# A change to a kernel

A Trainium2 kernel in raw Bass. Each change is traced through the code before it is run; then its result is given, and at the end why.

## The inputs

From the reference program:

~~~python
kernel_name = 'mk_seq_postln_d2_jaxref_r8_8f329f'
~~~

The reference program's inputs, by name, type and shape:

~~~text
L0_attn_x: float32 [2, 1024, 256]
L0_attn_w_qkv: float32 [256, 768]
L0_attn_w_out: float32 [256, 256]
L0_attn_ln_scale: float32 [16]
L0_attn_ln_bias: float32 [16]
L0_ffn_gate_w: float32 [2, 256]
L0_ffn_w_gate: float32 [2, 1024, 256]
L0_ffn_w_up: float32 [2, 1024, 256]
L0_ffn_w_down: float32 [2, 256, 1024]
L1_attn_Wq: float32 [256, 256]
L1_attn_bq: float32 [256]
L1_attn_Wk: float32 [256, 256]
L1_attn_bk: float32 [256]
L1_attn_Wv: float32 [256, 256]
L1_attn_bv: float32 [256]
L1_attn_Wo: float32 [256, 256]
L1_attn_bo: float32 [256]
L1_ffn_gate_w: float32 [256, 32]
L1_ffn_wg: float32 [32, 256, 96]
L1_ffn_wu: float32 [32, 256, 96]
L1_ffn_wd: float32 [32, 96, 256]
L1_ffn_sg: float32 [256, 192]
L1_ffn_su: float32 [256, 192]
L1_ffn_sd: float32 [192, 256]
~~~

## The kernel

This version passes the check below. Parts that the changes do not touch are left out, as marked.

~~~python
from contextlib import ExitStack
from itertools import count, zip_longest
import numpy as np
import concourse.bass as bass
from concourse import mybir
F32 = mybir.dt.float32
F32R = mybir.dt.float32r
BF16 = mybir.dt.bfloat16
ALU = mybir.AluOpType
ACT = mybir.ActivationFunctionType
X_AXIS = mybir.AxisListType.X
XY_AXES = mybir.AxisListType.XY
P = 128
BATCH, SEQ, CH = 2, 1024, 256
TILES = SEQ // P
HALF = TILES // 2
ALL_TILES = BATCH * TILES
KB = CH // P
BANK = 512
QCH = 512
# ... lines 21 to 33 left out
    def by(self, *name):
        self.sent += self.step
        assert self.at[name] == self.sent, name
        return self.sem
# ... lines 38 to 40 left out
    def wait_ge(self, signal, *name):
        value = signal.at[name]
        if self.reached.get(signal.sem, 0) < value:
            self.eng.wait_ge(signal.sem, value)
            self.reached[signal.sem] = value
class Ring:
    def __init__(self, n):
        self.free, self.at, self.n = [()] * n, 0, n
    def take(self):
        slot = self.at
        self.at = (self.at + 1) % self.n
        return slot, self.free[slot]
    def give(self, slot, *events):
        self.free[slot] = events
class Attention:
    def __init__(self, layer, heads, softmax, buf):
        self.layer, self.heads, self.softmax = layer, heads, softmax
        self.d = d = CH // heads
        self.rows = 32 if softmax else 64
        self.group = P // self.rows
        self.groups = heads // self.group
# ... lines 62 to 67 stand in the diff
        self.wo_lo = buf("wo_lo", [P, KB, CH], F32R)
        self.cos = buf("cos", [P, TILES, 2, d])
        self.sin = buf("sin", [P, TILES, 2, d])
        self.qk = buf("qk", [P, TILES, 2, CH])
        self.v = buf("v", [P, TILES, self.v_row])
        self.xt = buf("xt", [P, 2 * KB * SEQ], F32R)
        self.xt_hi = self.xt[:, 0:KB * SEQ].rearrange("p (k n) -> p k n", k=KB)
        self.xt_lo = self.xt[:, KB * SEQ:].rearrange("p (k n) -> p k n", k=KB)
        self.q_rows = buf("q_rows", [P, 2, TILES * P], F32R)
        self.k_rows = buf("k_rows", [P, 1, TILES * P], F32R)
# ... lines 78 to 85 stand in the diff
        else:
            self.qk_scale = buf("qk_scale", [P, d])
            self.qk_bias = buf("qk_bias", [P, d])
            self.mom = self.o_cols[:, 1, 0:ROTATING * 8 * heads].rearrange("p (u m g) -> p u m g", u=ROTATING, m=4)
# ... lines 90 to 95 left out
    def pieces(self, rows, slot):
        return rows[:, slot, :].rearrange("p (t h f) -> p t h f", t=TILES, h=self.group)
class Experts:
    def __init__(self, layer, groups, n_experts, buf):
# ... lines 100 to 105 stand in the diff
                      for n in ("gate", "up", "down")}
        self.silu = buf("silu", [P, 2, 512])
        self.hid = buf("hid", [P, 2, 512])
        self.hid_hi = buf("hid_hi", [P, 2, 512], F32R)
        self.hid_lo = buf("hid_lo", [P, 2, 512], F32R)
# ... lines 111 to 114 left out
        self.logits_t = buf("logits_t", [E, T])
        self.tot = buf("tot", [P, ALL_TILES])
        if E == 2:
            self.top = buf("top", [P, ALL_TILES])
# ... lines 119 to 124 stand in the diff
            self.rest = buf("rest", [P, ALL_TILES, E + 8 - TOP_K])
            self.comb = buf("comb", [P, ALL_TILES, E])
            self.comb_rows = buf("comb_rows", [P, ALL_TILES, P], F32R)
# ... lines 128 to 131 left out
    def weights(self, name, n, j, k, slot):
        f0, width, tiles, kind = self.groups[n]
        at = k * width * tiles + j * width
        return tuple(p[:, slot, at:at + width] for p in self.parts[name])
OUT = 6 * BANK
ROUTER_BANKS = (2 * BANK, 5 * BANK)
# ... lines 138 to 157 left out
    rows, slot = (A.q_rows, slot) if which == 0 else (A.k_rows, 0)
# ... lines 159 to 163 left out
def products(pe, dst, lhs, rhs, last=True):
# ... lines 165 to 168 left out
        inst = pe.matmul(dst, a, c, start=i == 0, stop=last and i == len(terms) - 1)
# ... lines 170 to 172 left out
def build_program(nc, ins, out):
    ctx = ExitStack()
    with ctx:
        def sb(name, shape, dt=F32, stack=ctx):
            return stack.enter_context(nc.sbuf_tensor(name, shape, dt))
        def signal(name, engine, step=1):
            return Signal(ctx.enter_context(nc.semaphore(name)), engine, step)
        psum = ctx.enter_context(nc.psum_tensor("psum", [P, 8 * BANK], F32))
        def pair_of_banks(slot, n=1024):
# ... lines 182 to 194 left out
        pick = sb("pick", [2, 2])
# ... lines 196 to 209 left out
        loaded = {}
        def loading(name):
            if name not in loaded:
                loaded[name] = signal(f"loaded_{name}", "DMA", DMA)
            return loaded[name].event()
        weights_loaded = signal("weights_loaded", "DMA", DMA)
        stored = signal("stored", "DMA", DMA)
        turned = signal("turned", "PE")
# ... lines 218 to 221 left out
        hidden = signal("hidden", "PE")
        downed = signal("downed", "PE")
        act_cut = signal("act_cut", "ACT")
        act_copied = signal("act_copied", "ACT")
        act_zeroed = signal("act_zeroed", "ACT")
# ... lines 227 to 236 left out
        added = signal("added", "DVE")
        normed = signal("normed", "DVE")
        routed = signal("routed", "DVE")
        multiplied = signal("multiplied", "DVE")
        pool_set = signal("pool_set", "POOL")
        pool_cut = signal("pool_cut", "POOL")
# ... lines 243 to 245 left out
        def walk(work_of):
            latest = {}
            def do(unit, **what):
                if unit in work_of:
                    work_of[unit](**what)
            def mark(sig, *name):
                latest[sig.engine] = sig.event(*name)
                return latest[sig.engine]
# ... lines 254 to 259 left out
            x_ready = [()] * (ALL_TILES // 4)
# ... lines 261 to 270 left out
            def plan_norm(g):
                ready = x_ready[g]
                names = [("ln", g, next(norm_count), i) for i in range(5)]
                def moments():
                    mark(normed, *names[0])
                    mark(normed, *names[1])
                    mark(normed, *names[2])
                    do("norm_moments", g=g, names=names, ready=ready)
                def root():
                    mark(rooted, *names[2])
                    do("norm_root", g=g, names=names)
                def scale():
                    mark(normed, *names[3])
# ... lines 284 to 290 stand in the diff
                cos_in, sin_in = loading(f"cos{L}"), loading(f"sin{L}")
                mark(act_cut, "w", L)
                w_ready = mark(dve_cut, "w", L)
# ... lines 294 to 304 left out
                if L == 0:
                    for name in ("bias0", "bias1", "pick"):
                        loading(name)
                    for i in range(7):
                        done = mark(pool_set, "bias", i)
# ... lines 310 to 315 stand in the diff
                if A.softmax:
                    pairs.n, pairs.at = 2, 0
                    for slot, free in enumerate((pairs.free[2], pairs.free[2], (*o_free[0], *o_free[1]))):
# ... lines 319 to 324 left out
                def x_to_channels(b, c, free):
                    cols = slice(c * 512, (c + 1) * 512)
                    return plan_to_channels(("x", L, b, c), [x[:, b * TILES + 4 * c + i, :] for i in range(4)],
                                            A.xt_hi[:, :, cols], A.xt_lo[:, :, cols], x_ready[2 * b + c], free)
                for b in range(BATCH):
                    before = before_next if b else start
# ... lines 331 to 486 left out
                    def weights(quad, c, step, maxima=((), ())):
# ... lines 488 to 490 left out
                        for h0 in (0, 2):
# ... lines 492 to 510 left out
                            do("scores", A=A, b=b, quad=quad, c=c, step=step, h0=h0, p_slot=p_slot, p_free=p_free,
                               slot=slot, slot_free=slot_free, q_slot=q_slot, k_slot=k_slot,
                               rows_ready=(*q_ready, *k_ready), qk_done=tuple(qk_done), on_pool=on_pool,
                               before=before, maxima=max_places(*units[0]) if units else None)
# ... lines 515 to 520 left out
                        if keys[0][0] >= 4 * c and poly:
# ... lines 522 to 524 left out
                            ready = [masked]
# ... lines 526 to 528 left out
                    def normalize(quad, t0=0, t1=TILES):
# ... lines 530 to 532 left out
                        pair, pair_free = pairs.take()
                        gone = mark(turned, "o", L, b, quad, t0)
                        if t1 == TILES:
                            oc_ring.give(oc, gone)
                        mark(normalized, L, b, quad, t0, "reciprocal")
# ... lines 538 to 544 stand in the diff
                        cols = slice(c * 512, (c + 1) * 512)
                        out_turned[c] = plan_to_channels(("ao", L, b, c), [A.ao[:, 4 * c + i, :] for i in range(4)],
                                                         A.xt_hi[:, :, cols], A.xt_lo[:, :, cols], (ready,),
# ... lines 548 to 646 left out
            def plan_experts(F, start):
# ... lines 648 to 653 left out
                def weight_parts(n):
# ... lines 655 to 660 left out
                    def cut(i, name, low):
# ... lines 662 to 666 left out
                        do("cut_weights", F=F, n=n, i=i, name=name, low=low, slot=box["slot"],
                           waits=(box["in"], *box["free"], *start))
# ... lines 669 to 673 left out
                for c in range(4):
                    cols = slice(c * 512, (c + 1) * 512)
                    xt_done.append(plan_to_channels(("fx", L, c), [x[:, 4 * c + i, :] for i in range(4)],
                                                    F.xt_hi[:, :, cols], F.xt_lo[:, :, cols], x_ready[c], start))
                banks = Ring(2)
                pairs.n, pairs.at = 3, 0
                all_pairs = tuple(e for free in (*pairs.free, *singles.free) for e in free)
# ... lines 681 to 694 stand in the diff
                        mark(hidden, L, "logits", c)
                        done = mark(act_copied, L, "logits", c)
                        do("logits", F=F, c=c, free=read[c % 2], xt_done=xt_done[c], gw_ready=gw_ready, start=start)
# ... lines 698 to 701 left out
                    do("turn_logits", F=F, waits=(*read[0], *read[1]), start=start)
                    yield
                def routing_two():
                    yield from logits_parts()
                    for i in range(2):
# ... lines 707 to 715 stand in the diff
                    mark(routed, L, "plus one")
                    mark(routed, L, "score")
                    do("route_score", F=F)
# ... lines 719 to 736 left out
                    free = (*banks.free[0], *banks.free[1])
                    for c in range(4):
                        mark(turned, "comb", L, c)
                        done = mark(act_copied, L, "comb", c)
# ... lines 741 to 747 stand in the diff
                    first, last = j == 0, j == tiles - 1
                    done = mark(downed, L, n, c, j)
                    bufs.give(slot, done)
                    scaled = kind[0] == "scaled"
# ... lines 752 to 768 stand in the diff
                        work += weight_parts(n + 1)
                    for c in range(4):
                        for j in range(tiles):
                            slot, free = banks.take()
# ... lines 773 to 784 left out
                            do("expert_tile", F=F, n=n, c=c, j=j, slot=slot, free=free, b_slot=b_slot, b_free=b_free,
                               w_slot=w_state[n, "gate"][0], w_ready=(w_state[n, "gate"][1], w_state[n, "up"][1]),
                               xt_done=xt_done[c], start=start, is_routed=is_routed, comb_done=tuple(comb_done),
                               picks_ready=tuple(picks_ready))
# ... lines 789 to 800 left out
                while pending:
                    down(*pending.pop())
                while work:
                    work.pop(0)()
# ... lines 805 to 819 stand in the diff
                stored.event(c)
        def scored_view(A, c, step, h0, p_slot, slot):
            w = key_steps(c)[step][1]
# ... lines 823 to 827 left out
        def _(sync):
            q = Queue(sync)
            def load(name, dst, src):
                sync.dma_start(dst, src).then_inc(loaded[name].by(), DMA)
# ... lines 832 to 860 left out
            def router_setup(F, start):
                for e in start:
                    q.wait_ge(*e)
                load(f"gw{F.layer}", F.gw[:], ins[f"router{F.layer}"].rearrange("(k p) n -> p k n", p=P))
# ... lines 865 to 871 stand in the diff
                L = F.layer
                for e in free:
# ... lines 874 to 887 left out
            walk(dict(begin=begin, attention_setup=attention_setup, bias_setup=bias_setup, router_setup=router_setup,
                     picks_setup=picks_setup, bring_weights=bring_weights, store=store))
            q.wait_ge(stored, ALL_TILES // 4 - 1)
        @block.tensor
        def _(pe):
            q = Queue(pe)
            scored_max = [None]
            def transposes(dst, tiles):
                for i, tile in enumerate(tiles):
                    inst = pe.transpose(dst[:, i * P:(i + 1) * P], tile, ident[:])
                return inst
# ... lines 899 to 1020 left out
            def project_out(A, b, c, slot, slot_free, turned_out, wo_ready, **_):
# ... lines 1022 to 1026 left out
                for i in range(4):
                    dst = psum[:, base + i * CH:base + (i + 1) * CH]
                    tk = slice((4 * c + i) * P, (4 * c + i + 1) * P)
                    inst = products(pe, dst, [(A.xt_hi[:, k, tk], A.xt_lo[:, k, tk]) for k in range(KB)],
                                    [(A.wo_hi[:, k, :], A.wo_lo[:, k, :]) for k in range(KB)], last=not A.softmax)
                    if A.softmax:
                        inst = pe.matmul(dst, ones[:], bias_rows[:, 3 * CH:4 * CH], start=False, stop=True)
                inst.then_inc(projected.by(A.layer, b, "out", c), 1)
            def logits(F, c, free, xt_done, gw_ready, **_):
                cols = slice(c * 512, (c + 1) * 512)
                base = ROUTER_BANKS[c % 2]
# ... lines 1038 to 1041 left out
                products(pe, psum[0:F.n, base:base + 512], [(F.gw_hi[:, k, :], F.gw_lo[:, k, :]) for k in range(KB)],
                         [(F.xt_hi[:, k, cols], F.xt_lo[:, k, cols]) for k in range(KB)]
                         ).then_inc(hidden.by(F.layer, "logits", c), 1)
            def turn_logits(F, waits, **_):
                E = F.n
                for e in waits:
                    q.wait_ge(*e)
                for t in range(ALL_TILES):
                    base = ROUTER_BANKS[0] + t * E
                    inst = pe.transpose(psum[:, base:base + E], F.logits_t[:, t * P:(t + 1) * P], ident[0:E, 0:E])
# ... lines 1052 to 1062 stand in the diff
                base = slot * 3 * BANK
                halves = [(F.xt_hi[:, k, cols], F.xt_lo[:, k, cols]) for k in range(KB)]
                q.wait_ge(*xt_done)
                for e in free:
                    q.wait_ge(*e)
                for i, name in enumerate(("gate", "up")):
                    q.wait_ge(*w_ready[i])
                    products(pe, psum[0:width, base + i * BANK:base + (i + 1) * BANK],
                             [F.weights(name, n, j, k, w_slot) for k in range(KB)], halves
                             ).then_inc(hidden.by(F.layer, n, c, j, name), 1)
                if is_routed:
                    for e in (*comb_done, *picks_ready):
                        q.wait_ge(*e)
                    pe.matmul(psum[0:width, base + 2 * BANK:base + 3 * BANK],
                              F.pick_f[:, f0 + j * width:f0 + (j + 1) * width], F.comb_t[:, cols], start=True, stop=True
                              ).then_inc(hidden.by(F.layer, n, c, j, "mix"), 1)
            def down(F, n, c, j, slot, w_slot, w_ready, first, last, out_free, **_):
                width = F.groups[n][1]
                w_hi, w_lo = (p[0:width, w_slot, j * CH:(j + 1) * CH] for p in F.parts["down"])
# ... lines 1082 to 1097 stand in the diff
            def copy(dst, src):
                return act.activation(dst, src, ACT.Copy)
            def attention_setup(A, start, **_):
                L = A.layer
                q.wait_ge(loaded[f"wqkv{L}"])
                for e in start:
                    q.wait_ge(*e)
                copy(A.w_hi[:, :, :].rearrange("p k n -> p (k n)"), stage[:, 0:KB * 3 * CH]
                     ).then_inc(act_cut.by("w", L), 1)
            def to_channels(name, hi, free, slot, **_):
                q.wait_ge(turned, *name)
                for e in free:
                    q.wait_ge(*e)
                copy(hi, pair_of_banks(slot).rearrange("p (k n) -> p k n", k=KB)).then_inc(act_cut.by(*name), 1)
            def project(A, b, t, slot, before, **_):
                base = slot * 1024
# ... lines 1114 to 1162 left out
            def weigh(A, b, quad, c, step, closes, oc, oc_free, **_):
# ... lines 1164 to 1168 left out
                bank = A.out_bank(c)
                copy(A.o_cols[:, oc, c * QCH:(c + 1) * QCH], psum[:, bank:bank + QCH]
                     ).then_inc(act_copied.by("o", A.layer, b, quad, c), 1)
            def norm_root(g, names):
                t0, t1 = 4 * g, 4 * g + 4
                q.wait_ge(normed, *names[2])
                act.activation(ln_sd[:, t0:t1], ln_sd[:, t0:t1], ACT.Sqrt).then_inc(rooted.by(*names[2]), 1)
# ... lines 1176 to 1182 stand in the diff
                               ACT.Copy, scale=0.0).then_inc(act_zeroed.by("pick", F.layer), 1)
            def logits(F, c, start, **_):
                base = ROUTER_BANKS[c % 2]
                q.wait_ge(hidden, F.layer, "logits", c)
                for e in start:
                    q.wait_ge(*e)
                copy(F.logits_t[:, c * 512:(c + 1) * 512], psum[0:F.n, base:base + 512]
                     ).then_inc(act_copied.by(F.layer, "logits", c), 1)
            def route_two(F):
                q.wait_ge(routed, F.layer, "before exp", 1)
                act.activation(F.prob[:], F.prob[:], ACT.Exp).then_inc(exped.by(F.layer, "router"), 1)
            def route_score(F):
                q.wait_ge(routed, F.layer, "logits")
                act.activation(F.logits[:], F.logits[:], ACT.Exp, scale=-1.0).then_inc(exped.by(F.layer, "router"), 1)
# ... lines 1197 to 1204 stand in the diff
                q.wait_ge(hidden, F.layer, n, c, j, "gate")
                for e in (*b_free, *start):
                    q.wait_ge(*e)
                act.activation(F.silu[0:width, b_slot, :], psum[0:width, base:base + BANK], ACT.Silu
                               ).then_inc(silued.by(F.layer, n, c, j), 1)
                q.wait_ge(multiplied, F.layer, n, c, j)
                copy(F.hid_hi[0:width, b_slot, :], F.hid[0:width, b_slot, :]).then_inc(act_cut.by(F.layer, n, c, j), 1)
# ... lines 1212 to 1218 stand in the diff
            def begin():
                q.wait_ge(*ident_in)
                dve.tensor_copy(ident_bf[:], ident[:])
                q.wait_ge(*later_in)
                dve.tensor_copy(later_bf[:], later[:]).then_inc(dve_set.by("masks"), 1)
            def attention_setup(A, start, **_):
                L = A.layer
                q.wait_ge(act_cut, "w", L)
# ... lines 1227 to 1233 left out
            def to_channels(name, hi, lo, slot, **_):
                q.wait_ge(act_cut, *name)
                dve.tensor_tensor(lo, pair_of_banks(slot).rearrange("p (k n) -> p k n", k=KB), hi.bitcast(F32),
                                  ALU.subtract).then_inc(dve_cut.by(*name), 1)
# ... lines 1238 to 1357 left out
            def project_out(A, b, c, slot, x_before, **_):
                g = 2 * b + c
                xs = x[:, 4 * g:4 * g + 4, :].rearrange("p t n -> p (t n)")
# ... lines 1361 to 1364 left out
            def norm_moments(g, names, ready):
# ... lines 1366 to 1368 left out
                for t in range(t0, t1):
                    inst = dve.bn_stats(ln_stats[:, t, :], x[:, t, :])
                inst.then_inc(normed.by(*names[0]), 1)
                q.wait_ge(normed, *names[0])
                for t in range(t0, t1):
                    inst = dve.bn_aggr(ln_mean_var[:, t, :], ln_stats[:, t, :])
                inst.then_inc(normed.by(*names[1]), 1)
# ... lines 1376 to 1378 left out
            def norm_scale(g, names):
# ... lines 1380 to 1383 left out
                for t in range(t0, t1):
                    inst = dve.tensor_scalar(x[:, t, :], x[:, t, :], ln_mean_var[:, t, 0:1], ln_rstd[:, t:t + 1],
# ... lines 1386 to 1391 stand in the diff
                dve.memset(F.comb_rows[:].bitcast(F32), 0.0).then_inc(dve_set.by("comb", F.layer), 1)
            def turn_logits(F, start, **_):
                E = F.n
                q.wait_ge(turned, F.layer, "logits")
                for e in start:
                    q.wait_ge(*e)
                dve.tensor_copy(F.logits[:], psum[:, ROUTER_BANKS[0]:ROUTER_BANKS[0] + ALL_TILES * E].rearrange(
                    "p (t n) -> p t n", n=E)).then_inc(routed.by(F.layer, "logits"), 1)
            def route_two(F):
                L, E = F.layer, F.n
                wide = [P, ALL_TILES, E]
                q.wait_ge(routed, L, "logits")
                dve.tensor_tensor(F.top[:], F.logits[:, :, 0], F.logits[:, :, 1], ALU.max
                                  ).then_inc(routed.by(L, "before exp", 0), 1)
                q.wait_ge(routed, L, "before exp", 0)
                dve.tensor_tensor(F.prob[:], F.logits[:], F.top[:].unsqueeze(2).to_broadcast(wide), ALU.subtract
                                  ).then_inc(routed.by(L, "before exp", 1), 1)
                q.wait_ge(exped, L, "router")
                dve.tensor_tensor(F.tot[:], F.prob[:, :, 0], F.prob[:, :, 1], ALU.add
                                  ).then_inc(routed.by(L, "after exp", 0), 1)
                q.wait_ge(routed, L, "after exp", 0)
                dve.reciprocal(F.tot[:], F.tot[:]).then_inc(routed.by(L, "after exp", 1), 1)
                q.wait_ge(routed, L, "after exp", 1)
                dve.tensor_tensor(F.prob[:], F.prob[:], F.tot[:].unsqueeze(2).to_broadcast(wide), ALU.mult
                                  ).then_inc(routed.by(L, "after exp", 2), 1)
                q.wait_ge(routed, L, "after exp", 2)
                dve.tensor_tensor(F.is_top[:, :, 0], F.prob[:, :, 0], F.prob[:, :, 1], ALU.is_ge
                                  ).then_inc(routed.by(L, "after exp", 3), 1)
                dve.tensor_tensor(F.is_top[:, :, 1], F.prob[:, :, 1], F.prob[:, :, 0], ALU.is_gt
                                  ).then_inc(routed.by(L, "after exp", 4), 1)
# ... lines 1422 to 1427 stand in the diff
                dve.tensor_scalar(F.logits[:], F.logits[:], 1.0, None, ALU.add).then_inc(routed.by(L, "plus one"), 1)
                q.wait_ge(routed, L, "plus one")
                q.wait_ge(dve_set, "score", L)
                dve.reciprocal(F.score[:, :, 0:F.n], F.logits[:]).then_inc(routed.by(L, "score"), 1)
            def route_best(F, half):
                q.wait_ge(routed, F.layer, "score")
                for t in range(half * 8, half * 8 + 8):
                    inst = dve.max(F.best[:, t, :], F.score[:, t, 0:F.n])
                inst.then_inc(routed.by(F.layer, "best", half), 1)
            def route_rest(F, half):
# ... lines 1438 to 1442 left out
                for t in range(half * 8, half * 8 + 8):
                    inst = dve.match_replace(F.rest[:, t, :], F.best[:, t, :], F.score[:, t, :], -2.0)
                inst.then_inc(routed.by(L, "rest", half), 1)
            def route_pick(F):
                L, E = F.layer, F.n
                sc = F.score[:, :, 0:E]
                q.wait_ge(routed, L, "rest", 1)
                dve.tensor_tensor(F.comb[:], F.rest[:, :, 0:E], sc, ALU.not_equal).then_inc(routed.by(L, "pick", 0), 1)
                q.wait_ge(routed, L, "pick", 0)
                dve.tensor_tensor(F.comb[:], F.comb[:], sc, ALU.mult).then_inc(routed.by(L, "pick", 1), 1)
                q.wait_ge(routed, L, "pick", 1)
                dve.tensor_reduce(F.tot[:], F.comb[:], X_AXIS, ALU.add).then_inc(routed.by(L, "pick", 2), 1)
            def route_share(F):
                L, E = F.layer, F.n
                wide = [P, ALL_TILES, E]
                q.wait_ge(routed, L, "pick", 2)
                dve.tensor_scalar(F.tot[:], F.tot[:], 1e-20, None, ALU.add).then_inc(routed.by(L, "share", 0), 1)
# ... lines 1460 to 1462 left out
                dve.tensor_tensor(F.comb[:], F.comb[:], F.tot[:].unsqueeze(2).to_broadcast(wide), ALU.mult
                                  ).then_inc(routed.by(L, "share", 2), 1)
                q.wait_ge(routed, L, "share", 2)
                q.wait_ge(dve_set, "comb", L)
                dve.tensor_copy(F.comb_rows[:, :, 0:E], F.comb[:]).then_inc(routed.by(L, "share", 3), 1)
                q.wait_ge(routed, L, "share", 3)
                dve.tensor_tensor(F.comb_rows[:, :, E:2 * E], F.comb[:], F.comb_rows[:, :, 0:E].bitcast(F32),
                                  ALU.subtract).then_inc(routed.by(L, "share", 4), 1)
            def expert_tile(F, n, c, j, slot, b_slot, b_free, is_routed, **_):
                L, width = F.layer, F.groups[n][1]
                base = slot * 3 * BANK
                silu = F.silu[0:width, b_slot, :]
                q.wait_ge(silued, L, n, c, j)
                if is_routed:
                    q.wait_ge(hidden, L, n, c, j, "mix")
# ... lines 1478 to 1480 left out
                q.wait_ge(hidden, L, n, c, j, "up")
                for e in b_free:
# ... lines 1483 to 1512 stand in the diff
            def copy(dst, src):
                return copy_on_pool(pool, dst, src)
            def attention_setup(A, start, **_):
# ... lines 1516 to 1523 left out
                q.wait_ge(loaded[f"wo{L}"])
                copy(hi, src).then_inc(pool_cut.by("wo hi", L), 1)
                q.wait_ge(pool_cut, "wo hi", L)
                pool.tensor_tensor(A.wo_lo[:, :, :].rearrange("p k n -> p (k n)"), src, hi.bitcast(F32), ALU.subtract
                                   ).then_inc(pool_cut.by("wo", L), 1)
            def bias_setup():
                def step(i, inst):
                    inst.then_inc(pool_set.by("bias", i), 1)
# ... lines 1532 to 1618 left out
                rows, cols = (width, tiles * CH) if name == "down" else (P, KB * width * tiles)
# ... lines 1620 to 1629 left out
            def expert_tile(F, n, c, j, b_slot, **_):
                width = F.groups[n][1]
# ... lines 1632 to 1645 left out
def constants(n_experts, expert_width):
# ... lines 1647 to 1655 left out
    i = np.arange(P)
    return {
        "ident": np.eye(P, dtype=f32),
# ... lines 1659 to 1665 stand in the diff
    import concourse.bacc as bacc
    from concourse.bass_utils import run_bass_kernel_spmd
    a = {k: np.asarray(v) for k, v in inputs.items()}
    width = a["L1_ffn_wd"].shape[0] * a["L1_ffn_wd"].shape[1]
# ... lines 1670 to 1689 left out
    feeds, ins = {}, {}
# ... lines 1691 to 1693 left out
        ins[name] = nc.dram_tensor(f"in_{name}", value.shape, mybir.dt.from_np(value.dtype),
                                   kind="ExternalInput").ap()
# ... lines 1696 to 1699 left out
~~~

## The check

Each version is built for the chip and then run in the instruction-level simulator with its race detector on. The run must end, and the outputs must be finite and agree with the reference within bounds. A version can fail by a data race, a semaphore race, a deadlock, NaN or inf, wrong values, a read of memory that it has not written, or a refusal by the build. The simulator fills memory that was never written with NaN and refuses most reads of bytes that still belong to an earlier tile.

## Change 1, to the kernel above

~~~diff
--- before.py
+++ after.py
@@ -62,6 +62,8 @@
         self.quads = heads // 4
         self.groups_per_quad = 4 // self.group
         self.v_row = heads * (d + 1) + 32
+        self.o_cols = buf("o_cols", [P, 2, SEQ])
+        self.ao = buf("ao", [P, TILES, CH])
         self.w_hi = buf("wqkv_hi", [P, KB, 3 * CH], F32R)
         self.w_lo = buf("wqkv_lo", [P, KB, 3 * CH], F32R)
         self.wo_hi = buf("wo_hi", [P, KB, CH], F32R)
@@ -78,8 +80,6 @@
         self.qt = buf("qt", [P, 4, SEQ], F32R)
         self.kt = buf("kt", [P, 4, SEQ], F32R)
         self.probs = buf("probs", [P, WEIGHTS_AHEAD + 3, 4, QCH])
-        self.o_cols = buf("o_cols", [P, 2, SEQ])
-        self.ao = buf("ao", [P, TILES, CH])
         self.o_rcp = buf("o_rcp", [P, 2, TILES, 4])
         if softmax:
             self.neg_max = buf("neg_max", [P, 2, 2, TILES, 4])
@@ -100,6 +100,7 @@
         self.layer, self.groups, self.n = layer, groups, n_experts
         T = BATCH * SEQ
         E = n_experts
+        self.ysum = buf("ysum", [P, KB, T])
         self.xt_hi = buf("fxt_hi", [P, KB, T], F32R)
         self.xt_lo = buf("fxt_lo", [P, KB, T], F32R)
         self.parts = {n: (buf(f"{n}_hi", [P, 2, 1024], F32R), buf(f"{n}_lo", [P, 2, 1024], F32R))
@@ -119,6 +120,12 @@
             self.prob = buf("prob", [P, ALL_TILES, E])
             self.is_top = buf("is_top", [P, ALL_TILES, E])
             self.coef = buf("coef", [P, ALL_TILES, E])
+            self.comb_rows = buf("comb_rows", [P, ALL_TILES, 2 * E], F32R)
+            self.comb_t = buf("comb_t", [2 * E, T], F32R)
+            self.pick_raw = buf("pick_raw", [2 * E, E * P])
+            self.pick_f = buf("pick_f", [2 * E, E * P], F32R)
+            self.coef_all = buf("coef_all", [P, E, T])
+            self.part = buf("part", [P, KB, 512])
         else:
             self.score = buf("score", [P, ALL_TILES, E + 8 - TOP_K])
             self.best = buf("best", [P, ALL_TILES, 8])
@@ -284,7 +291,7 @@
                     x_ready[g] = (mark(normed, *names[4]),)
                     do("norm_scale", g=g, names=names)
                 return [moments, root, scale]
-            def plan_attention(A, start):
+            def plan_attention(A, start, late=()):
                 L, poly = A.layer, not A.softmax
                 HG = A.group
                 w_in, wo_in = loading(f"wqkv{L}"), loading(f"wo{L}")
@@ -310,6 +317,8 @@
                     do("bias_setup")
                     stage_free[0] = (wo_ready, done)
                 q_ring, probs_ring, oc_ring = Ring(2), Ring(WEIGHTS_AHEAD + 3), Ring(2)
+                for slot in range(2):
+                    oc_ring.give(slot, *late)
                 kt_ring = Ring(4)
                 qt_ring = (Ring(2), Ring(2)) if A.softmax else (Ring(4),)
                 k_turned = [(), ()]
@@ -538,7 +547,7 @@
                         done = mark(normalized, L, b, quad, t0)
                         pairs.give(pair, done)
                         do("normalize", A=A, b=b, quad=quad, t0=t0, t1=t1, oc=oc, o_ready=tuple(o_ready), pair=pair,
-                           pair_free=pair_free, before=before)
+                           pair_free=pair_free, before=(*before, *late))
                         return done
                     out_turned = {}
                     def turn_out(c, ready):
@@ -681,14 +690,14 @@
                 for slot in range(2):
                     banks.give(slot, *all_pairs)
                 out_free = [tuple(e for free in o_free for e in free) + all_pairs]
-                comb_done, coef_ready, picks_ready = [], [], []
+                comb_done, coef_ready, picks_ready, sum_ready = [], {}, [], {}
+                loading(f"pick_f{L}")
                 if E != 2:
                     mark(dve_set, "score", L)
                     mark(dve_set, "comb", L)
-                    loading("pick_f")
                     mark(act_zeroed, "pick set", L)
-                    picks_ready.append(mark(act_zeroed, "pick", L))
-                    do("picks_setup", F=F, start=start)
+                picks_ready.append(mark(act_zeroed, "pick", L))
+                do("picks_setup", F=F, start=start)
                 def logits_parts():
                     read = [all_pairs, all_pairs]
                     for c in range(4):
@@ -707,9 +716,25 @@
                         mark(routed, L, "before exp", i)
                     mark(exped, L, "router")
                     for i in range(6):
-                        done = mark(routed, L, "after exp", i)
-                    coef_ready.append(done)
+                        mark(routed, L, "after exp", i)
+                    for i in range(2):
+                        mark(routed, L, "share", i)
                     do("route_two", F=F)
+                    yield
+                    read = [(), ()]
+                    for c in range(4):
+                        mark(turned, "comb", L, c)
+                        done = mark(act_copied, L, "comb", c)
+                        do("turn_comb", F=F, c=c, waits=read[c % 2])
+                        read[c % 2] = (done,)
+                        comb_done.append(done)
+                    for e in range(E):
+                        for c in range(4):
+                            mark(hidden, L, "coef", e, c)
+                            done = mark(act_copied, L, "coef", e, c)
+                            do("spread_coef", F=F, e=e, c=c, waits=(comb_done[c], *read[c % 2], *picks_ready))
+                            read[c % 2] = (done,)
+                            coef_ready[e, c] = done
                 def routing_many():
                     yield from logits_parts()
                     mark(exped, L, "router")
@@ -741,7 +766,7 @@
                         do("turn_comb", F=F, c=c, waits=(comb_done[c - 2],) if c > 1 else free)
                         comb_done.append(done)
                 bufs = Ring(2)
-                pending, work, laid_anew = [], [], []
+                pending, work, laid_anew, late = [], [], [], []
                 def down(n, c, j, slot, bank_slot):
                     f0, width, tiles, kind = groups[n]
                     w_slot, w_ready = w_state[n, "down"]
@@ -752,17 +777,26 @@
                     if last:
                         if c == 3:
                             w_ring.give(w_slot, done)
-                        for i in range(4 if scaled else 1):
-                            total = mark(added, L, "experts", n, c, i)
+                        left = sum_ready[c] = mark(added, L, "left", n, c)
+                        if scaled and n:
+                            sum_ready[c] = mark(added, L, "sum", n, c)
                     do("down", F=F, n=n, c=c, j=j, slot=slot, w_slot=w_slot, w_ready=w_ready, first=first, last=last,
-                       out_free=out_free[0] if first else (), coef_ready=tuple(coef_ready), x_before=x_ready[c],
-                       scaled=scaled, kind=kind)
+                       out_free=out_free[0] if first else (), coef=kind[1] if scaled else None,
+                       coef_ready=coef_ready[kind[1], c] if scaled and last else None)
                     if last:
-                        out_free[0] = (total,)
-                        x_ready[c] = (total,)
+                        out_free[0] = (left,)
                         if n == len(groups) - 1:
                             laid_anew[:] = fence()
-                            work.extend(plan_norm(c))
+                            work.extend([lambda: None, lambda: back(c)])
+                def back(c):
+                    slot, free = banks.take()
+                    gone = mark(turned, L, "back", c)
+                    done = mark(added, L, "back", c)
+                    banks.give(slot, done)
+                    do("back", F=F, c=c, slot=slot, free=free, ready=sum_ready[c], x_before=x_ready[c])
+                    x_ready[c] = (done,)
+                    late[:] = [gone]
+                    work.extend(plan_norm(c))
                 for n, (f0, width, tiles, kind) in enumerate(groups):
                     routing = (routing_two() if E == 2 else routing_many()) if n == 0 else None
                     if n + 1 < len(groups):
@@ -805,15 +839,15 @@
                 for slot in range(3):
                     pairs.give(slot, latest["PE"], latest["DVE"])
                 o_free[:] = [(latest["PE"], latest["DVE"])] * 2
-                return tuple(laid_anew)
+                return tuple(laid_anew), tuple(late)
             x_ready[0] = (loading("x0"),)
             mark(dve_set, "masks")
             for c in range(1, ALL_TILES // 4):
                 x_ready[c] = (loading(f"x{c}"),)
             do("begin")
             free = plan_attention(attention0, ())
-            free = plan_experts(experts0, free)
-            free = plan_attention(attention1, free)
+            free, late = plan_experts(experts0, free)
+            free = plan_attention(attention1, free, late)
             plan_experts(experts1, free)
             for c in range(ALL_TILES // 4):
                 do("store", c=c, ready=x_ready[c])
@@ -865,7 +899,7 @@
             def picks_setup(F, start):
                 for e in start:
                     q.wait_ge(*e)
-                load("pick_f", F.pick_raw[:], ins["pick_f"])
+                load(f"pick_f{F.layer}", F.pick_raw[:], ins[f"pick_f{F.layer}"])
             def bring_weights(F, n, free):
                 f0, width, tiles, _ = F.groups[n]
                 cols = width * tiles
@@ -1052,11 +1086,25 @@
                 inst.then_inc(turned.by(F.layer, "logits"), 1)
             def turn_comb(F, c, waits):
                 bank = (2 + 3 * (c % 2)) * BANK
-                q.wait_ge(routed, F.layer, "share", 4)
+                q.wait_ge(routed, F.layer, "share", 1 if F.n == 2 else 4)
                 for e in waits:
                     q.wait_ge(*e)
-                transposes(psum[:, bank:bank + 512], [F.comb_rows[:, 4 * c + i, :].bitcast(F32) for i in range(4)]
+                transposes(psum[0:F.comb_t.shape[0], bank:bank + 512],
+                           [F.comb_rows[:, 4 * c + i, :].bitcast(F32) for i in range(4)]
                            ).then_inc(turned.by("comb", F.layer, c), 1)
+            def spread_coef(F, e, c, waits):
+                bank = ROUTER_BANKS[c % 2]
+                for w in waits:
+                    q.wait_ge(*w)
+                pe.matmul(psum[:, bank:bank + 512], F.pick_f[:, e * P:(e + 1) * P], F.comb_t[:, c * 512:(c + 1) * 512],
+                          start=True, stop=True).then_inc(hidden.by(F.layer, "coef", e, c), 1)
+            def back(F, c, slot, free, ready, **_):
+                base = slot * 3 * BANK
+                for e in free:
+                    q.wait_ge(*e)
+                q.wait_ge(*ready)
+                tiles = [F.ysum[:, k, t * P:(t + 1) * P] for t in range(4 * c, 4 * c + 4) for k in range(KB)]
+                transposes(psum[:, base:base + 1024], tiles).then_inc(turned.by(F.layer, "back", c), 1)
             def expert_tile(F, n, c, j, slot, free, w_slot, w_ready, xt_done, is_routed, comb_done, picks_ready, **_):
                 f0, width, tiles, kind = F.groups[n]
                 cols = slice(c * 512, (c + 1) * 512)
@@ -1082,16 +1130,17 @@
                 q.wait_ge(*w_ready)
                 for e in out_free:
                     q.wait_ge(*e)
-                for a, w in ((F.hid_hi, w_hi), (F.hid_hi, w_lo), (F.hid_lo, w_hi)):
-                    q.wait_ge(*((act_cut if a is F.hid_hi else pool_cut), F.layer, n, c, j))
-                    for i in range(4):
-                        inst = pe.matmul(psum[:, OUT + i * CH:OUT + (i + 1) * CH], a[0:width, slot, i * P:(i + 1) * P], w,
-                                         start=first and a is F.hid_hi and w is w_hi and i % 2 == 0,
-                                         stop=last and a is F.hid_lo, skip_group_check=True)
+                for h, w in ((F.hid_hi, w_hi), (F.hid_hi, w_lo), (F.hid_lo, w_hi)):
+                    q.wait_ge(*((act_cut if h is F.hid_hi else pool_cut), F.layer, n, c, j))
+                    for k in range(KB):
+                        inst = pe.matmul(psum[:, OUT + k * BANK:OUT + (k + 1) * BANK], w[:, k * P:(k + 1) * P],
+                                         h[0:width, slot, :], start=first and h is F.hid_hi and w is w_hi,
+                                         stop=last and h is F.hid_lo, skip_group_check=True)
                 inst.then_inc(downed.by(F.layer, n, c, j), 1)
             walk(dict(to_channels=to_channels, project=project, turn=turn, max_unit=max_unit, turn_max=turn_max,
                      scores=scores, weigh=weigh, normalize=normalize, project_out=project_out, logits=logits,
-                     turn_logits=turn_logits, turn_comb=turn_comb, expert_tile=expert_tile, down=down))
+                     turn_logits=turn_logits, turn_comb=turn_comb, spread_coef=spread_coef, expert_tile=expert_tile,
+                     down=down, back=back))
         @block.scalar
         def _(act):
             q = Queue(act)
@@ -1176,7 +1225,10 @@
             def picks_setup(F, start):
                 for e in start:
                     q.wait_ge(*e)
-                q.wait_ge(loaded["pick_f"])
+                q.wait_ge(loaded[f"pick_f{F.layer}"])
+                if F.n == 2:
+                    copy(F.pick_f[:], F.pick_raw[:]).then_inc(act_zeroed.by("pick", F.layer), 1)
+                    return
                 copy(F.pick_f[0:2 * F.n, :], F.pick_raw[:]).then_inc(act_zeroed.by("pick set", F.layer), 1)
                 q.wait_ge(*ident_in)
                 act.activation(F.pick_f[2 * F.n:P, :], ident[0:P - 2 * F.n, 0:1].to_broadcast([P - 2 * F.n, F.F]),
@@ -1197,8 +1249,13 @@
             def turn_comb(F, c, **_):
                 bank = (2 + 3 * (c % 2)) * BANK
                 q.wait_ge(turned, "comb", F.layer, c)
-                copy(F.comb_t[:, c * 512:(c + 1) * 512], psum[:, bank:bank + 512]
+                copy(F.comb_t[:, c * 512:(c + 1) * 512], psum[0:F.comb_t.shape[0], bank:bank + 512]
                      ).then_inc(act_copied.by(F.layer, "comb", c), 1)
+            def spread_coef(F, e, c, **_):
+                bank = ROUTER_BANKS[c % 2]
+                q.wait_ge(hidden, F.layer, "coef", e, c)
+                copy(F.coef_all[:, e, c * 512:(c + 1) * 512], psum[:, bank:bank + 512]
+                     ).then_inc(act_copied.by(F.layer, "coef", e, c), 1)
             def expert_tile(F, n, c, j, slot, b_slot, b_free, start, **_):
                 width = F.groups[n][1]
                 base = slot * 3 * BANK
@@ -1212,7 +1269,7 @@
             walk(dict(attention_setup=attention_setup, to_channels=to_channels, project=project, head_centre=head_centre,
                      head_root=head_root, cut=cut, turn=turn, turn_max=turn_max, scores=scores,
                      weigh=weigh, norm_root=norm_root, picks_setup=picks_setup, logits=logits, route_two=route_two,
-                     route_score=route_score, turn_comb=turn_comb, expert_tile=expert_tile))
+                     route_score=route_score, turn_comb=turn_comb, spread_coef=spread_coef, expert_tile=expert_tile))
         @block.vector
         def _(dve):
             q = Queue(dve)
@@ -1386,6 +1443,8 @@
                                              ALU.subtract, ALU.mult)
                 inst.then_inc(normed.by(*names[4]), 1)
             def picks_setup(F, start):
+                if F.n == 2:
+                    return
                 for e in start:
                     q.wait_ge(*e)
                 dve.memset(F.score[:], -1.0).then_inc(dve_set.by("score", F.layer), 1)
@@ -1422,6 +1481,11 @@
                 q.wait_ge(routed, L, "after exp", 4)
                 dve.tensor_tensor(F.coef[:], F.prob[:], F.is_top[:], ALU.mult
                                   ).then_inc(routed.by(L, "after exp", 5), 1)
+                q.wait_ge(routed, L, "after exp", 5)
+                dve.tensor_copy(F.comb_rows[:, :, 0:E], F.coef[:]).then_inc(routed.by(L, "share", 0), 1)
+                q.wait_ge(routed, L, "share", 0)
+                dve.tensor_tensor(F.comb_rows[:, :, E:2 * E], F.coef[:], F.comb_rows[:, :, 0:E].bitcast(F32),
+                                  ALU.subtract).then_inc(routed.by(L, "share", 1), 1)
             def route_score(F):
                 L = F.layer
                 q.wait_ge(exped, L, "router")
@@ -1483,30 +1547,39 @@
                     q.wait_ge(*e)
                 dve.tensor_tensor(F.hid[0:width, b_slot, :], psum[0:width, base + BANK:base + 2 * BANK], silu, ALU.mult
                                   ).then_inc(multiplied.by(L, n, c, j), 1)
-            def down(F, n, c, j, last, scaled, kind, coef_ready, x_before, **_):
+            def down(F, n, c, j, last, coef, coef_ready, **_):
                 if not last:
                     return
                 L = F.layer
+                cols = slice(c * 512, (c + 1) * 512)
+                y = psum[:, OUT:OUT + KB * BANK].rearrange("p (k n) -> p k n", k=KB)
+                total = F.ysum[:, :, cols]
                 q.wait_ge(downed, L, n, c, j)
-                for e in (*coef_ready, *x_before):
-                    q.wait_ge(*e)
-                if scaled:
-                    for i in range(4):
-                        t = 4 * c + i
-                        dve.scalar_tensor_tensor(
-                            x[:, t, :], psum[:, OUT + i * CH:OUT + (i + 1) * CH], F.coef[:, t, kind[1]:kind[1] + 1],
-                            x[:, t, :], ALU.mult, ALU.add).then_inc(added.by(L, "experts", n, c, i), 1)
-                else:
-                    xs = x[:, 4 * c:4 * c + 4, :].rearrange("p t n -> p (t n)")
-                    dve.tensor_tensor(xs, psum[:, OUT:OUT + 1024], xs, ALU.add
-                                      ).then_inc(added.by(L, "experts", n, c, 0), 1)
+                if coef is None:
+                    inst = dve.tensor_tensor(total, y, total, ALU.add) if n else dve.tensor_copy(total, y)
+                    inst.then_inc(added.by(L, "left", n, c), 1)
+                    return
+                q.wait_ge(*coef_ready)
+                dve.tensor_tensor(F.part[:] if n else total, y,
+                                  F.coef_all[:, coef, cols].unsqueeze(1).to_broadcast([P, KB, 512]), ALU.mult
+                                  ).then_inc(added.by(L, "left", n, c), 1)
+                if n:
+                    q.wait_ge(added, L, "left", n, c)
+                    dve.tensor_tensor(total, F.part[:], total, ALU.add).then_inc(added.by(L, "sum", n, c), 1)
+            def back(F, c, slot, x_before, **_):
+                base = slot * 3 * BANK
+                xs = x[:, 4 * c:4 * c + 4, :].rearrange("p t n -> p (t n)")
+                q.wait_ge(turned, F.layer, "back", c)
+                for e in x_before:
+                    q.wait_ge(*e)
+                dve.tensor_tensor(xs, psum[:, base:base + 1024], xs, ALU.add).then_inc(added.by(F.layer, "back", c), 1)
             walk(dict(begin=begin, attention_setup=attention_setup, to_channels=to_channels, project=project,
                      rope_sum=rope_sum, head_mean=head_mean, head_centre=head_centre, head_spread=head_spread,
                      head_root=head_root, head_scale=head_scale, cut=cut, max_unit=max_unit, cut_max=cut_max,
                      scores=scores, normalize=normalize, project_out=project_out, norm_moments=norm_moments,
                      norm_scale=norm_scale, picks_setup=picks_setup, turn_logits=turn_logits, route_two=route_two,
                      route_score=route_score, route_best=route_best, route_rest=route_rest, route_pick=route_pick,
-                     route_share=route_share, expert_tile=expert_tile, down=down))
+                     route_share=route_share, expert_tile=expert_tile, down=down, back=back))
         @block.gpsimd
         def _(pool):
             q = Queue(pool)
@@ -1659,7 +1732,8 @@
         "later": np.stack([np.where(i[None, :] > i[:, None], f32(MASKED), f32(0)),
                            np.where(i[None, :] < i[:, None], f32(MASKED), f32(0))], 1),
         "pick": np.eye(2, dtype=f32),
-        "pick_f": np.tile(np.repeat(np.eye(n_experts, dtype=f32), expert_width, axis=1), (2, 1)),
+        "pick_f0": np.tile(np.repeat(np.eye(2, dtype=f32), P, axis=1), (2, 1)),
+        "pick_f1": np.tile(np.repeat(np.eye(n_experts, dtype=f32), expert_width, axis=1), (2, 1)),
         "cos0": cos0, "sin0": sin0, "cos1": cos1, "sin1": sin1,
     }
 def kernel(**inputs):
~~~

### Trace

1. Hunks in order.
 - Attention: `o_cols` and `ao` move to the front of the layer buffers, 8192 + 8192 bytes per partition.
 - Experts: `ysum` [P,2,2048] F32, 16384 bytes, goes first. For E=2, `comb_rows`, `comb_t`, `pick_raw`, `pick_f`, `coef_all` and `part` are new.
 - Plan: a `late` event reaches `oc_ring` and `normalize`. `pick_f{L}` is loaded for both layers. `routing_two` gains share, comb and coef steps. `down` marks "left" and "sum". A new `back` step takes an expert bank pair.
 - Sync: the DMA source gets a name per layer.
 - PE: `turn_comb` is sized by `comb_t`; `spread_coef` and `back` are new; `down` swaps its operands.
 - ACT: `picks_setup`, `turn_comb`, `spread_coef`.
 - DVE: `picks_setup` returns early, `route_two` has a tail, `down` is rewritten, `back` is new.
 - Constants: `pick_f0`, `pick_f1`.

2. `down` on PE. For k=0 and k=1 the output is `psum[:, OUT + k*BANK ...]`, banks 6 and 7. The stationary operand is `w[:, k*128:(k+1)*128]` (width rows, 128 columns) and the moving one is `h[0:width, slot, :]` with 512 columns. The result is channels by tokens, 512 fp32, exactly one bank. `start` is true once per bank on the first tile, for (hid_hi, w_hi). `w is w_hi` compares the same object, as the tuple holds the unpacked names. The old `i % 2` rule served two groups in one bank; now each bank has one group, so no first flag clears another's bits.

3. `down` on DVE, n=0 and scaled: `total` = y * coef, where y is [P,2,512] from PSUM and coef is SBUF [P,512] broadcast over k. Only one tensor input is in PSUM, which is legal. For n>0, `part` is written, waited for through "left", then summed. `by(L, "left", n, c)` and `by(L, "sum", n, c)` follow the planning order, and the condition `scaled and n` matches the DVE branch. Expert 0 gives `coef=0`, and the test is `coef is None`, so 0 is handled.

4. The old wait on `x_before` is gone from `down`. Is `ysum` read by DVE at n=1, c=0 ordered after its write at n=0? The Trainium skill's page on VectorE says the DRAIN does not make a same-engine read after write safe. PE's first `down` of (1,0) waits for `out_free[0]` = left(0,3), a later `added` value than left(0,0) or sum(0,0). DVE then waits for `downed`. For c=3 at n, PE waited for left(n,2), later than sum(n-1,3). The chain covers each chunk.

5. Can `part` be overwritten while sum(n,c) reads it? PE waits only for left(n,c). With four tiles per chunk (weight slots of 1024 elements at width 128), the down steps of c+1 need `multiplied` of tiles j=1..3, which DVE issues after sum(n,c). `hid` is then cut, and PE waits for the cut before `downed`. The new write comes behind that. With a one-tile chunk only DVE's strict FIFO would remain, and this is a write after a read. No fault is visible.

6. PSUM of the router. Tile banks are 0,1 and 3,4, the output is 6,7, and the router uses 2 and 5. `turn_comb` c=0 writes bank 2 with no reader wait, but it waits for `routed share 1`, after DVE's read of the logits from bank 2. Bank 5 was released before `turn_logits`, which waits for both `read` entries. c=2 waits for the ACT copy of c=0. `spread_coef` (0,0) waits for comb copy c=2 through `read[0]`; (1,3) waits for coef copy (1,1) or later. No two engines meet there.

7. Values of the spread. `comb_rows` columns 0..1 hold the rounded coefficients and 2..3 the remainders, all written. The transpose of [128,4] gives `psum[0:4]`, and `comb_t` is [4,2048]. `pick_f0` is [4,256], with ones in rows e and e+2 over columns e*128..e*128+127. The product is hi+lo of expert e on all partitions. The shape matches `pick_raw` [2E, E*P] = [4,256]. ACT copies into the F32R `pick_f` after `start` and the load. The wait `picks_ready` precedes each matmul.

8. Event names. For E=2 only `mark(act_zeroed, "pick", L)` is made and ACT increments just that, then returns. For the other layer, "pick set" then "pick" match as before. `hidden` uses (L,"coef",e,c) on both sides, and so does `act_copied`. `routed` runs "after exp" 0..5, then "share" 0,1, in DVE's order, each RAW with its wait.

9. `coef_ready[kind[1], c]` is now a dictionary lookup at planning time. Does `routing_two` finish before the first scaled chunk is planned? The lines that advance the generator are left out. The older version also needed `coef_ready` filled by then, or it would have had no wait; the new stage adds one yield. This cannot be settled here and remains a risk.

10. `back(c)`. The closure takes `c` from `down`'s parameter, so each lambda keeps its own. PE waits for `free` and `sum_ready[c]`, then writes eight 128-column fp32 transposes to 1024 columns: banks 0,1 or 3,4. The order "t then k" gives token rows of 256 channels, the layout of `xs`. DVE waits for `turned back` and `x_before` and adds. PE's older reads of `x` (fx transposes) precede `back` on PE and MATMULs complete in program order, so the write to `x` is ordered. `banks.give(slot, done)` protects the next user. `plan_norm(c)` follows with the new `x_ready`.

11. Overlay. `laid_anew` is fenced at the last `down`, before `back(3)` reads `ysum`. Are other buffers left unprotected? `ysum` is 16384 bytes = `o_cols` + `ao` if both layouts start at one base, as the reordering implies. `part` and `coef_all` are finished at the fence, which follows the "sum" mark. `o_cols` slots get `late` in both ring slots; `ao` gets it in `normalize`. `late` is the last `turned back`, c=3, and `while work` drains before the return.

12. What of `mom`, which lives in `o_cols[:, 1]` and does not pass through `oc_ring`? It overlaps `ysum` k=0, tokens from 1024, read by `back(2)` and `back(3)`. Head moments exist only where `softmax` is false, in attention0, and attention0 comes before the first `ysum` write; attention1 has no `mom`. So `mom` does not meet these reads.

13. First `ysum` write against attention0: DVE reaches it through `downed`, PE's program order and ACT's `start` wait. New E=2 buffers: `comb_rows` follows DVE's `start` wait in `turn_logits`, and `comb_t` follows ACT's in `logits`.

14. Space: E=2 grows by 16384+256+8192+1024+1024+16384+4096 = 47360 bytes. The printed expert buffers then come to roughly 155 KiB beside 16 KiB of `x`. The total cannot be formed because the stage and other buffers are left out; there seems to be room.

15. Weighing. No race or wrong index is found. The riskiest access is PE's late read of `ysum`, closed by `oc_ring.give(slot, *late)` and `before=(*before, *late)`. What remains open is generator progress at the `coef_ready` lookup and the SBUF total. The forecast is a pass.

Verdict before the run: it passes the check (chance of passing: 82 in 100).

### Result

The version passed the check.

## Why change 1 passed

A near version deadlocked:

~~~text
DeadlockException: Deadlock detected!
simulate(): machine quiescent with 62 timeline(s) still parked — deadlock:
  core 0 I-11991: parked on SemWait { wait: SyncWait { sync_type: semaphore, id: 102, ant_name: Some("turned"), wait_mode: sem_ge_imm, wait_value: Some(66), wait_reg: None }, receive_overhead_ns: 8 }
  core 0 I-14721: parked on SemWait { wait: SyncWait { sync_type: semaphore, id: 115, ant_name: Some("silued"), wait_mode: sem_ge_imm, wait_value: Some(5), wait_reg: None }, receive_overhead_ns: 11 }
[cut]
~~~

From that version to this one:

~~~diff
--- before.py
+++ after.py
@@ -725,7 +725,8 @@
                     for c in range(4):
                         mark(turned, "comb", L, c)
-                        read[c % 2] = (mark(act_copied, L, "comb", c),)
-                        do("turn_comb", F=F, c=c, waits=read[c % 2] if c > 1 else ())
-                        comb_done.append(read[c % 2][0])
+                        done = mark(act_copied, L, "comb", c)
+                        do("turn_comb", F=F, c=c, waits=read[c % 2])
+                        read[c % 2] = (done,)
+                        comb_done.append(done)
                     for e in range(E):
                         for c in range(4):
~~~

The easiest place to break is the new comb stage, where one `read` entry must name the previous user of a router bank. Here `done = mark(act_copied, L, "comb", c)` is made first, `do("turn_comb", F=F, c=c, waits=read[c % 2])` passes the old entry, and only then comes `read[c % 2] = (done,)`. At c=2 PE waits for the copy of c=0, at c=3 for that of c=1; c=0 and c=1 get empty tuples.

The near version stored the new mark first and passed `read[c % 2] if c > 1 else ()`. At c=2 PE waited for ACT's copy of c=2, while ACT's copy waits in `q.wait_ge(turned, "comb", F.layer, c)` for PE's transpose of c=2. That is a cycle. The wait on `turned` for 66 is likely this ACT wait; the wait on `silued` for 5 is likely DVE in `expert_tile`, starved behind ACT. PE's own wait is not in the visible part of the message.

The deciding rule comes from the code: a wait may name only an event whose producer does not depend on work that the waiting engine issues behind that wait. The passing order also keeps the bank reuse ordered, since the transpose of c=2 follows the copy out of bank 2.

On a chip. No chip run of this version is shown, and a pass in the simulator leaves that open.

The trace in hindsight. The forecast was right. Step 6 decided it: "c=2 waits for the ACT copy of c=0" is the fact that separates this version from the near one, though it was used for bank conflicts and the cycle was not named.

Step 4: "later than left(0,0) or sum(0,0)" is false in part: `if scaled and n` makes no sum at n=0; only left(0,0) exists.

Step 14: "roughly 155 KiB" is false: the printed E=2 expert buffers, without the lines left out, total 154368 bytes, about 151 KiB. The growth of 47360 bytes recounts correctly.

The run settles step 9's doubt about the `coef_ready` lookup and step 14's about space; both rested on left-out lines. Step 5's tile overlap rested partly on the unseen order of pending `down` calls.

To carry over. When a planning loop keeps the last reader of each alternating bank, check on the first reused slot that the wait is taken from the table before the current trip's own completion event is stored in it; otherwise the producer waits for its own consumer.
